# A change to a kernel

A Trainium2 kernel in raw Bass. Each change is traced through the code before it is run; then its result is given, and at the end why.

## The inputs

From the reference program:

~~~python
kernel_name = 'mk_vit_tower_postln_d1_tok_img768_r4_138674'
~~~

The reference program's inputs, by name, type and shape:

~~~text
x: float32 [8, 3, 512, 192]
L0_tok_freq_bands: float32 [6]
L0_tok_W: float32 [192, 6912]
L0_attn_w_qkv: float32 [576, 192]
L0_attn_b_qkv: float32 [576]
L0_attn_w_proj: float32 [192, 192]
L0_attn_b_proj: float32 [192]
L0_ffn_gate_w: float32 [8, 192]
L0_ffn_w13: float32 [8, 1024, 192]
L0_ffn_w2: float32 [8, 192, 512]
L0_ffn_norm_w: float32 [8, 192]
~~~

## The kernel

This version passes the check below. Parts that the changes do not touch are left out, as marked.

~~~python
from contextlib import ExitStack
import concourse.bass as bass
from concourse import mybir
F32 = mybir.dt.float32
F32R = mybir.dt.float32r
U32 = mybir.dt.uint32
ALU = mybir.AluOpType
ACT = mybir.ActivationFunctionType
AX = mybir.AxisListType
P = 128
BATCHES = 8
SEQ = 512
TILES = SEQ // P
TOKENS = BATCHES * SEQ
D = 192
HALF = D // 2
VALUES = 3 * D
BANDS = 6
XCHUNKS = 5
ANGLES = 4 * BANDS + BANDS // 2
KTILES = 2 * ANGLES
HEADS, HD = 12, 16
GROUPS = 6
# ... lines 24 to 28 left out
NOWHERE = 1 << 20
ROUND = 12582912.0
TWO_PI = 6.283185
# ... lines 32 to 45 stand in the diff
    n = ANGLES - A_FIRST
# ... lines 47 to 60 stand in the diff
    buf = nc.dram_tensor("slot_rows", (SLOTS, ROW), F32).ap()
    ybuf = nc.dram_tensor("pick_out", (TOKENS * TOPK, D), F32).ap()
    h1d = nc.dram_tensor("h1_rows", (BATCHES, P, TILES * D), F32).ap()
    with ExitStack() as keep:
        sb = lambda name, shape: keep.enter_context(nc.sbuf_tensor(name, shape, F32))
# ... lines 66 to 73 left out
def tok_attention(nc, x, fband, wtok, wqkv, wproj, gate, consts, spread, buf, ybuf, h1d, cst, gap_all, kept_all):
    with ExitStack() as ctx:
        sb = lambda name, shape, dt=F32: ctx.enter_context(nc.sbuf_tensor(name, shape, dt))
        ps = lambda name, shape: ctx.enter_context(nc.psum_tensor(name, shape, F32))
        sem = lambda name: ctx.enter_context(nc.semaphore(name))
        wk = sb("wk", [P, KTILES, D])
        fb = sb("fb", [P, 9])
        xt = sb("xt", [P, XCHUNKS, SEQ])
        turn = sb("turn", [P, RING_T, SEQ])
        frac = sb("frac", [P, RING_T, SEQ])
        feat = sb("feat", [P, RING_F, SEQ])
        h = sb("h", [P, TILES, D])
        hres = sb("hres", [P, TILES, D])
        hTh = sb("hTh", [P, 2, SEQ], F32R)
        hTl = sb("hTl", [HALF, 2, SEQ], F32R)
        h1T = sb("h1T", [HALF, 2, SEQ])
        wqh = sb("wqh", [HALF + 1, 2, 3 * D], F32R)
        wql = sb("wql", [HALF + 1, 2, 3 * D], F32R)
        spr = sb("spr", [HALF, 2, 3, 2, HALF], F32R)
        high = sb("high", [HALF, 2, 2, SEQ], F32R)
        low = sb("low", [HALF, 2, 2, SEQ], F32R)
# ... lines 95 to 101 stand in the diff
        wp = sb("wp", [P, QUADS, D])
        r = sb("r", [P, TILES, D])
        stats = sb("stats", [P, TILES, 6])
        mv = sb("mv", [P, TILES, 2])
        rstd = sb("rstd", [P, TILES])
        h1 = sb("h1", [P, TILES, D])
# ... lines 108 to 117 left out
        both = sb("both", [P, TILES, E])
# ... lines 119 to 122 left out
        base = sb("base", [P, TILES * TOPK])
        far = sb("far", [P, TILES * TOPK])
        sidx_f = sb("sidx_f", [P, TILES * TOPK])
# ... lines 126 to 133 stand in the diff
        x_in = [sem(f"x_in{c}") for c in range(XCHUNKS)]
        fills = sem("fills")
        filled = sem("filled")
        preset = sem("preset")
# ... lines 138 to 140 left out
        h_in, hres_in = sem("h_in"), sem("hres_in")
        full = sem("full")
        left = [sem(f"left{j}") for j in range(2)]
        parts_in = sem("parts_in")
# ... lines 145 to 151 stand in the diff
        h1_in, h1_saved, z_free = sem("h1_in"), sem("h1_saved"), sem("z_free")
        ss_in, rz_in = sem("ss_in"), sem("rz_in")
        picks_in, z_in = sem("picks_in"), sem("z_in")
# ... lines 155 to 160 left out
        ident = cst[:, C_ID:C_ID + P]
        wq_raw = z[0:HALF + 1, :, :, :].rearrange("p t k d -> p (t k d)")[:, 0:6 * D].rearrange("p (h n) -> p h n", h=2)
        spread_raw = [b[0:HALF, :, :].rearrange("p t d -> p (t d)")[:, 0:6 * HALF] for b in (r, h1)]
        block = ctx.enter_context(nc.Block())
        def following(make, bt, nxt):
            def ahead(a):
                if bt is not None and a + RING_T < ANGLES:
                    make(bt, a + RING_T)
                elif nxt is not None:
                    make(nxt, a + RING_T - ANGLES)
            return ahead
        def heads(u, s):
            return kx[0:HALF, 4 * u:4 * u + 4, :].rearrange("p (g s) n -> p g s n", s=2)[:, :, s, :]
        raw = tokacc[0:HALF, :, :].rearrange("p (g t) n -> p g (t n)", g=2)
        def filled_up(eng, i, u):
            p, n = place(i, u)
            eng.wait_ge(full, 2 * n + p + 1)
            return pair[p]
        def has_left(eng, i, u):
            p, n = place(i, u)
            eng.wait_ge(left[p], n + 2)
        @block.sync
        def _(sp):
# ... lines 184 to 198 left out
            for j in range(SLOTS // P // 20):
                sp.dma_start(rows[:, j * n:(j + 1) * n],
                             pr[:, :, :, :].rearrange("p a b s -> p (a b s)")[:, 0:n]).then_inc(filled, 16)
            rows = ybuf.rearrange("(p s) d -> p (s d)", p=P)
            n = QUADS * SEQ
            for j in range(8):
                sp.dma_start(rows[:, j * n:(j + 1) * n],
                             osb[:, :, :].rearrange("p q s -> p (q s)")).then_inc(filled, 16)
            def load_x(bt):
                for c in range(XCHUNKS):
                    last = min(6 * (c + 1), ANGLES)
                    sp.wait_ge(turn_in, (bt - 1) * ANGLES + last)
                    sp.wait_ge(frac_in, (bt - 1) * ANGLES + last)
                    sp.dma_start(xt[:, c, :], x[bass.ds(bt, 1), :, c, :].rearrange("a p s -> (a p) s")).then_inc(x_in[c], 16)
            def save_h1(j):
                sp.wait_ge(h1_in, j + 1)
                sp.dma_start(h1d[bass.ds(j, 1)].rearrange("a p n -> (a p) n"),
                             h1[:, :, :].rearrange("p t d -> p (t d)")).then_inc(h1_saved, 16)
# ... lines 217 to 224 left out
        def _(dve):
            def band(a):
                return (a // BANDS, a % BANDS) if a < 4 * BANDS else (4, BANDS + a - 4 * BANDS)
            def turns(bt, a):
# ... lines 229 to 233 left out
                nc.vector.tensor_scalar(turn[:, a % RING_T, :], xt[:, c, :], fb[:, f:f + 1], ROUND,
                                        ALU.mult, ALU.add).then_inc(turn_in, 1)
            def angle(bt, a):
# ... lines 237 to 239 left out
                dve.wait_ge(turn_in, bt * ANGLES + a + 1)
                dve.wait_ge(frac_in, bt * ANGLES + a + 1)
                nc.vector.scalar_tensor_tensor(out=frac[:, s, :], in0=turn[:, s, :], scalar=ROUND,
                                               in1=frac[:, s, :], op0=ALU.subtract,
                                               op1=ALU.subtract).then_inc(sine_arg, 1)
                if a + 1 < ANGLES:
                    turns(bt, a + 1)
# ... lines 247 to 256 stand in the diff
                    nc.vector.tensor_copy(high[:, 1, :, :], raw).then_inc(khigh_in, 1)
                dve.wait_ge(khigh_in if w else qhigh_in, bt + 1)
                nc.vector.tensor_tensor(low[:, w, :, :], raw, high[:, w, :, :].bitcast(F32),
                                        ALU.subtract).then_inc(low_in, 1)
            def normalise(i, q):
                dve.wait_ge(osb_in, i * QUADS + q + 1)
                dve.sem_inc(alone, 1)
                nc.vector.stream_shuffle(den[:, :], osb[:, q, :], [16 + m % 16 for m in range(32)]).then_inc(norm_step, 1)
                dve.wait_ge(norm_step, i * NORM_STEPS + 2 * q + 1)
                nc.vector.reciprocal(den[:, :], den[:, :]).then_inc(norm_step, 1)
                dve.wait_ge(norm_step, i * NORM_STEPS + 2 * q + 2)
                nc.vector.tensor_tensor(osb[:, q, :], osb[:, q, :], den[:, :], ALU.mult).then_inc(onorm_in, 1)
                dve.wait_ge(onorm_in, i * QUADS + q + 1)
            def tail(j, i, u0, ahead):
# ... lines 271 to 276 left out
                p = filled_up(dve, i, u0)
                dve.wait_ge(hres_in, j + 1)
                nc.vector.tensor_tensor(r[:, :, :], p[:, :, :].rearrange("p b (t n) -> p (b t) n", n=256)[:, :, 0:D],
                                        hres[:, :, :], ALU.add).then_inc(left[place(i, u0)[0]], 1)
                has_left(dve, i, u0)
# ... lines 282 to 292 left out
                for t in range(TILES):
                    last = nc.vector.tensor_scalar(h1[:, t, :], r[:, t, :], mv[:, t, 0:1], rstd[:, t:t + 1],
                                                   ALU.subtract, ALU.mult)
                last.then_inc(h1_in, 1)
                p = filled_up(dve, i, u0 + 1)
                nc.vector.tensor_copy(h1T[:, :, :], p[0:HALF, :, :]).then_inc(left[place(i, u0 + 1)[0]], 1)
# ... lines 299 to 302 left out
                for t in range(TILES):
                    nc.vector.tensor_scalar(z[:, t, :, 0:D], h1[:, t, :].unsqueeze(1).to_broadcast([P, TOPK, D]),
                                            rz[:, t:t + 1], 2.0, ALU.mult, ALU.mult)
# ... lines 306 to 308 left out
                step(nc.vector.tensor_scalar(dst[:, :], dst[:, :], float(SEQ * TOPK), None, ALU.add))
                p = filled_up(dve, i, u0 + 2)
                nc.vector.tensor_copy(lg[:, :, :], p[:, 0, 0:TILES * E].rearrange("p (t e) -> p t e", e=E)
                                      ).then_inc(left[place(i, u0 + 2)[0]], 1)
                has_left(dve, i, u0 + 2)
# ... lines 314 to 322 left out
                step(nc.vector.tensor_tensor(gap_all[:, bass.ds(j * TILES, TILES)],
                                             mx8[:, :, 1], mx8[:, :, 0], ALU.subtract))
                after_step()
                step(nc.vector.tensor_tensor(
                    oh[:, :, :], cst[:, C_IOTA:C_IOTA + E].unsqueeze(1).to_broadcast([P, TILES * TOPK, E]),
                    idx[:, :].unsqueeze(2).to_broadcast([P, TILES * TOPK, E]), ALU.is_equal))
# ... lines 329 to 338 left out
                p = filled_up(dve, i, u0 + 3)
                nc.vector.tensor_copy(posx[:, :, :], p[:, 0, 0:TILES * E].rearrange("p (t e) -> p t e", e=E)
                                      ).then_inc(left[place(i, u0 + 3)[0]], 1)
                has_left(dve, i, u0 + 3)
                step(nc.vector.tensor_copy(run[:, 0, :], run[:, TILES, :]))
                step(nc.vector.tensor_tensor(
                    sel[:, :, :].rearrange("p (t k) e -> p t k e", k=TOPK), ohk,
                    posx[:, :, :].unsqueeze(2).to_broadcast([P, TILES, TOPK, E]), ALU.mult))
                step(nc.vector.tensor_scalar(base[:, :], idx[:, :], float(CAP), None, ALU.mult))
                after_step()
                step(nc.vector.tensor_reduce(pos[:, :], sel[:, :, :], AX.X, ALU.add))
                after_step()
                step(nc.vector.tensor_scalar(far[:, :], pos[:, :], float(CAP), float(SLOTS), ALU.is_ge, ALU.mult))
# ... lines 352 to 361 left out
            def attention(i, bt, nxt, has_tail=True):
                ahead = following(angle, bt, nxt)
                for u in range(QS, P_UNITS):
                    if u < KS and (u - QS) % 2:
                        p = filled_up(dve, i, u)
                        nc.vector.tensor_copy(qx[0:HALF, 2 * (u - QS):2 * (u - QS) + 2, :], p[0:HALF, :, :]
                                              ).then_inc(left[place(i, u)[0]], 1)
                    if u >= KS:
                        p = filled_up(dve, i, u)
                        dve.wait_ge(kx_in, i * 3 + u - KS + 1)
                        nc.vector.tensor_scalar(heads(u - KS, 1), p[0:HALF, :, :], cst[0:HALF, C_MASK + 1:C_MASK + 2],
                                                None, ALU.mult).then_inc(left[place(i, u)[0]], 1)
                    if u == QS + 1 and has_tail:
                        normalise(i - 1, QUADS - 1)
                    for a in P_ANGLES.get(u, []):
                        ahead(a)
                if has_tail:
                    tail(i - 1, i, P_UNITS, ahead)
                else:
# ... lines 381 to 404 stand in the diff
            dve.wait_ge(fills, 2)
            nc.vector.memset(pr[:, :, :, :].rearrange("p a b s -> p (a b s)")[:, 0:20 * ROW]
                             .rearrange("p (s d) -> p s d", d=ROW)[:, :, D].bitcast(U32), NOWHERE).then_inc(fills, 1)
            dve.sem_inc(left[0], 1)
            dve.sem_inc(left[1], 1)
            dve.sem_inc(h1_saved, 16)
            dve.wait_ge(fband_in, 16)
            for a in range(ANGLES):
                angle(0, a)
# ... lines 414 to 420 stand in the diff
                        nc.vector.tensor_copy(hTh[HALF:P, 0, :], cst[HALF:P, C_ONE:C_ONE + 1].to_broadcast([P - HALF, SEQ]))
                        nc.vector.tensor_copy(dst[:, :], cst[:, C_DST:C_DST + TILES * TOPK])
                    hd = a - 8
                    nc.vector.tensor_copy(kx[HALF:P, hd, :],
                                          cst[HALF:P, C_ID + HALF + hd:C_ID + HALF + hd + 1].to_broadcast([P - HALF, SEQ])
                                          ).then_inc(preset, 1)
            dve.wait_ge(parts_in, 1)
            nc.vector.tensor_tensor(wql[:, :, :], wq_raw, wqh[:, :, :].bitcast(F32), ALU.subtract).then_inc(preset, 1)
# ... lines 429 to 436 stand in the diff
            with dve.Fori(1, BATCHES - 2) as i:
                attention(i, i + 1, i + 2)
            attention(BATCHES - 2, BATCHES - 1, None)
            attention(BATCHES - 1, None, None)
            normalise(BATCHES - 1, QUADS - 1)
            tail(BATCHES - 1, BATCHES - 1, UNITS - 1, following(angle, None, None))
        @block.scalar
        def _(act):
            def product(bt, a):
                c, f = (a // BANDS, a % BANDS) if a < 4 * BANDS else (4, BANDS + a - 4 * BANDS)
                if a % BANDS == 0:
# ... lines 448 to 450 left out
                nc.scalar.activation(frac[:, a % RING_T, :], xt[:, c, :], ACT.Copy,
                                     scale=fb[:, f:f + 1]).then_inc(frac_in, 1)
            def features(bt, a, more=True):
                s = a % RING_T
                act.wait_ge(sine_arg, bt * ANGLES + a + 1)
                act.wait_ge(feat_free, bt * KTILES + 2 * a + 1)
                nc.scalar.activation(feat[:, 2 * a % RING_F, :], frac[:, s, :], ACT.Sin,
                                     scale=-TWO_PI).then_inc(feat_in, 1)
                act.wait_ge(cosine_arg, bt * ANGLES + a + 1)
                act.wait_ge(feat_free, bt * KTILES + 2 * a + 2)
                nc.scalar.activation(feat[:, (2 * a + 1) % RING_F, :], turn[:, s, :], ACT.Sin,
                                     bias=cst[:, C_HPI:C_HPI + 1], scale=-TWO_PI).then_inc(feat_in, 1)
                if a + RING_T < ANGLES:
                    product(bt, a + RING_T)
                elif more:
                    product(bt + 1, a + RING_T - ANGLES)
            def embedding_leaves(bt):
                act.wait_ge(feat_free, bt * KTILES + KTILES + RING_F)
                if not isinstance(bt, int):
                    act.wait_ge(hres_in, bt)
                elif bt > 0:
                    act.wait_ge(hres_in, bt)
                nc.scalar.activation(h[:, :, :], tokacc[:, :, 0:D], ACT.Copy).then_inc(h_in, 1)
            def tail(j, ahead):
                for a in T_ANGLES[0]:
                    ahead(a)
                act.wait_ge(h1_in, j + 1)
                act.wait_ge(z_free, j + 1)
                for t in range(TILES):
                    last = nc.scalar.activation(z[:, t, 0, 0:D], h1[:, t, :], ACT.Square, accum_out=ss[:, t:t + 1])
                last.then_inc(ss_in, 1)
# ... lines 482 to 500 stand in the diff
                        nc.scalar.activation(qx[0:HALF, 2 * (u - QS):2 * (u - QS) + 2, :], p[0:HALF, :, :], ACT.Copy
                                             ).then_inc(left[place(i, u)[0]], 1)
                    if u >= KS:
                        p = filled_up(act, i, u)
                        nc.scalar.activation(heads(u - KS, 0), p[0:HALF, :, :], ACT.Copy,
                                             scale=cst[0:HALF, C_MASK:C_MASK + 1]).then_inc(kx_in, 1)
                    for a in P_ANGLES.get(u, []):
                        ahead(a)
                if has_tail:
                    tail(i - 1, ahead)
# ... lines 511 to 530 stand in the diff
                        u = ub + 2 * n + j
                        p = filled_up(act, i, u)
                        nc.scalar.activation(pr[:, n % 2, 2 * j:2 * j + 2, :], p[:, :, :], ACT.Exp,
                                             scale=HD ** -0.5).then_inc(left[place(i, u)[0]], 1)
# ... lines 535 to 543 left out
            for a in range(ANGLES):
                features(0, a)
                if a == 12:
                    act.wait_ge(loaded, 16 * 5)
                    nc.scalar.activation(wqh[:, :, :], wq_raw, ACT.Copy).then_inc(parts_in, 1)
                    for w in range(2):
# ... lines 550 to 557 stand in the diff
            act.wait_ge(filled, 16 * 12)
            act.wait_ge(preset, PRESETS)
# ... lines 560 to 564 left out
            tail(BATCHES - 1, following(features, None, None))
        @block.tensor
        def _(pe):
            def embed(bt, a):
# ... lines 569 to 575 stand in the diff
                        last = nc.tensor.matmul(tokacc[:, t, 0:D], feat[:, kt % RING_F, t * P:(t + 1) * P],
                                                wk[:, kt, :], start=(kt == 0 and t % 2 == 0),
                                                stop=(kt == KTILES - 1), skip_group_check=True)
                    last.then_inc(feat_free, 1)
            def pair_free(i, u):
# ... lines 581 to 592 stand in the diff
                p = pair_free(i, u0)
                for t in range(TILES):
                    for q in range(QUADS):
                        last = nc.tensor.matmul(p[:, t // 2, (t % 2) * 256:(t % 2) * 256 + D],
                                                osb[:, q, t * P:(t + 1) * P], wp[:, q, :],
                                                start=(q == 0), stop=(q == QUADS - 1))
                last.then_inc(full, 1)
# ... lines 600 to 606 stand in the diff
                p = pair_free(i, u0 + 2)
                for t in range(TILES):
                    for k in range(2):
                        last = nc.tensor.matmul(p[:, 0, t * E:(t + 1) * E], h1T[:, k, t * P:(t + 1) * P], gw[:, k, :],
                                                start=(k == 0), stop=(k == 1))
                last.then_inc(full, 1)
                for a in T_ANGLES[2]:
                    angle(a)
                pe.wait_ge(picks_in, j + 1)
                p = pair_free(i, u0 + 3)
                nc.tensor.matmul(p[:, 0, 0:TILES * E], cst[:, C_UP:C_UP + P],
                                 both[:, :, :].rearrange("p t e -> p (t e)"), start=True, stop=False)
                nc.tensor.matmul(p[:, 0, 0:TILES * E], cst[:, C_ONE:C_ONE + P],
                                 run[:, 0:TILES, :].rearrange("p t e -> p (t e)"), start=False, stop=True).then_inc(full, 1)
                for a in T_ANGLES[3]:
                    angle(a)
            terms = [(w, hh, k) for w, hh in ((wqh, hTh), (wql, hTh), (wqh, hTl)) for k in range(2)]
            rows_of = lambda hh, k: slice(0, HALF + 1 if k == 0 and hh is hTh else HALF)
            def products(bt, w, steps):
                for n in steps:
# ... lines 627 to 629 left out
                    if n == 0 and w:
                        pe.wait_ge(low_in, 2 * bt + w)
                    cols = slice(w * D + g * HALF, w * D + (g + 1) * HALF)
                    ins = nc.tensor.matmul(raw[:, g, :], ww[rows, k, cols], hh[rows, k, :],
# ... lines 634 to 649 stand in the diff
                    for s in range(2):
                        g = 2 * (u - first) + s
                        nc.tensor.matmul(p[0:HALF, s, :], spr[:, w, g % 3, 0, :], high[:, w, g // 3, :],
# ... lines 653 to 655 left out
                    last.then_inc(full, 1)
                    for a in P_ANGLES.get(u, []):
                        angle(a)
                if has_tail:
                    tail(i - 1, i, P_UNITS, bt)
                else:
                    for a in [a for gap in T_ANGLES for a in gap]:
                        angle(a)
# ... lines 664 to 674 stand in the diff
                    last.then_inc(full, 1)
# ... lines 676 to 689 stand in the diff
                    has_left(pe, i, ub + 2 * n + 1)
# ... lines 691 to 703 stand in the diff
                            hd = 4 * (n // TILES) + 2 * s + m
                            last = nc.tensor.matmul(p[:, m, :], kx[:, hd, t * P:(t + 1) * P], qx[:, hd // 2, :],
                                                    start=True, stop=True)
# ... lines 707 to 712 stand in the diff
            pe.sem_inc(feat_free, RING_F)
            pe.sem_inc(pr_free, 2)
            for a in range(ANGLES):
                embed(0, a)
            pe.wait_ge(loaded, 16 * 5)
            pe.wait_ge(parts_in, 3)
# ... lines 719 to 726 stand in the diff
            with pe.Fori(1, BATCHES - 1) as i:
                attention(i, i + 1)
            attention(BATCHES - 1, None)
            tail(BATCHES - 1, BATCHES - 1, UNITS - 1, None)
        @block.gpsimd
        def _(pool):
            nhalf = cst[:, C_NHALF:C_NHALF + TILES]
            def keep_h(i):
                pool.wait_ge(h_in, i + 1)
                pool.sem_inc(alone, 1)
                nc.gpsimd.tensor_copy(hres[:, :, :], h[:, :, :]).then_inc(hres_in, 1)
            def tail(j):
                pool.wait_ge(var_in, j + 1)
                pool.sem_inc(alone, 1)
                nc.gpsimd.tensor_scalar(rstd[:, :], mv[:, :, 1], 1e-5, None, ALU.add).then_inc(pool_step, 1)
                pool.wait_ge(pool_step, j * POOL_STEPS + 1)
                nc.gpsimd.tensor_tensor(rstd[:, :], rstd[:, :], nhalf, ALU.pow).then_inc(rstd_in, 1)
                pool.wait_ge(ss_in, j + 1)
                pool.sem_inc(alone, 1)
                nc.gpsimd.tensor_scalar(rz[:, :], ss[:, :], 4.0 / D, 1e-6, ALU.mult, ALU.add).then_inc(pool_step, 1)
                pool.wait_ge(pool_step, j * POOL_STEPS + 2)
                nc.gpsimd.tensor_tensor(rz[:, :], rz[:, :], nhalf, ALU.pow).then_inc(rz_in, 1)
# ... lines 749 to 764 left out
            with pool.Fori(1, BATCHES) as i:
                tail(i - 1)
                keep_h(i)
                scatter(i - 1)
            tail(BATCHES - 1)
            scatter(BATCHES - 1)
def experts(nc, nw, w13, w2, buf, ybuf, h1d, cst, h1_all, cw, gap_all, kept_all):
# ... lines 772 to 775 left out
    with ExitStack() as ctx:
        sb = lambda name, shape, dt=F32: ctx.enter_context(nc.sbuf_tensor(name, shape, dt))
        ps = lambda name, shape: ctx.enter_context(nc.psum_tensor(name, shape, F32))
        sem = lambda name: ctx.enter_context(nc.semaphore(name))
# ... lines 780 to 799 left out
        psT = [ps(f"psT{s}", [P, 2, GS]) for s in range(2)]
        psG = [ps(f"psG{c}", [P, 2, GS]) for c in range(CH)]
        psY = [ps(f"psY{s}", [P, 2, 256]) for s in range(2)]
# ... lines 803 to 815 left out
        ident = cst[:, C_ID:C_ID + P]
        block = ctx.enter_context(nc.Block())
        def following(ep, m, more):
            return (ep, m + 1) if m + 1 < PG else (ep + 1, 0) if more else None
        @block.sync
        def _(sp):
# ... lines 822 to 832 left out
            def pair(ep, first=False):
# ... lines 834 to 842 left out
            pair(0, first=True)
            with sp.Fori(1, E // 2) as ep:
                weights(ep, 0)
                pair(ep)
        @block.tensor
        def _(pe):
            def turn(ep, m):
                pe.wait_ge(z_got[m % NG], (ep * 2 + m // NG + 1) * 16)
                pe.wait_ge(zl_in, ep * PG + m + 1)
                for k in range(2):
                    for s in range(2):
                        last = nc.tensor.transpose(psT[m % 2][0:HALF, k, s * P:(s + 1) * P],
                                                   zin[m % NG][:, s, k * HALF:(k + 1) * HALF], ident)
# ... lines 856 to 880 left out
            def pair(ep, more, first=False):
                for m in range(PG):
                    nxt = following(ep, m, more)
# ... lines 884 to 891 left out
            pair(0, True, first=True)
            with pe.Fori(1, E // 2 - 1) as ep:
                pair(ep, True)
            pair(E // 2 - 1, False)
            output(E // 2 - 1, PG - 1)
        def pieces(p, scale):
            return [(w13r[p][:, k, :], w13h[p][:, k, :], w13l[p][:, k, :], scale[:, k, :]) for k in range(2)] + \
# ... lines 899 to 901 left out
        def _(act):
            def split(ep, p, x):
                raw, hi, _, scale = pieces(p, (nwp, nwq)[p])[x]
# ... lines 905 to 909 left out
                nc.scalar.activation(hi, raw, ACT.Copy, scale=scale).then_inc(wh_in, 1)
            def group(ep, m):
# ... lines 912 to 914 left out
                nc.scalar.activation(zh[m % 2][:, :, :], psT[m % 2][0:HALF, :, :], ACT.Copy).then_inc(zh_in, 1)
            def high(ep, m, c):
# ... lines 917 to 919 left out
                nc.scalar.activation(ah[m % 2][:, c, :], av[:, c, :], ACT.Copy).then_inc(ah_in, 1)
            def leave(ep, m):
# ... lines 922 to 924 left out
                nc.scalar.activation(ysb[m % 2][:, :, :], psY[m % 2][:, :, 0:D], ACT.Copy).then_inc(y_in, 1)
            def pair(ep, more, first=False):
                for m in range(PG):
                    nxt = following(ep, m, more)
# ... lines 929 to 942 left out
                    if m in SPLITS and (more or not SPLITS[m][0]):
# ... lines 944 to 950 left out
            pair(0, True, first=True)
            with act.Fori(1, E // 2 - 1) as ep:
                pair(ep, True)
            pair(E // 2 - 1, False)
            leave(E // 2 - 1, PG - 1)
        @block.vector
        def _(dve):
# ... lines 958 to 963 left out
            def split(ep, p, x):
                if x == 0:
                    scale_of(ep, p)
                raw, hi, lo, scale = pieces(p, (nwp, nwq)[p])[x]
                dve.wait_ge(wh_in, (2 * ep + p) * 3 + x + 1)
                nc.vector.scalar_tensor_tensor(out=lo, in0=raw, scalar=scale, in1=hi.bitcast(F32), op0=ALU.mult,
                                               op1=ALU.subtract).then_inc(wl_in, 1)
            def group(ep, m):
                dve.wait_ge(zh_in, ep * PG + m + 1)
                nc.vector.tensor_tensor(zl[m % 2][:, :, :], psT[m % 2][0:HALF, :, :], zh[m % 2][:, :, :].bitcast(F32),
                                        ALU.subtract).then_inc(zl_in, 1)
            def low(ep, m, c):
                dve.wait_ge(ah_in, (ep * PG + m) * CH + c + 1)
                nc.vector.tensor_tensor(al[m % 2][:, c, :], av[:, c, :], ah[m % 2][:, c, :].bitcast(F32),
                                        ALU.subtract).then_inc(al_in, 1)
            def pair(ep, more):
                for m in range(PG):
                    nxt = following(ep, m, more)
                    if nxt:
                        group(*nxt)
                    for c in range(CH):
# ... lines 985 to 988 left out
                        nc.vector.tensor_tensor(av[:, c, :], sg[:, c, :], psG[c][:, 1, :], ALU.mult).then_inc(av_in, 1)
# ... lines 990 to 994 left out
                    if m in SPLITS and (more or not SPLITS[m][0]):
# ... lines 996 to 1000 left out
            done = [0]
            def step(ins):
                done[0] += 1
                ins.then_inc(weight_step, 1)
                dve.wait_ge(weight_step, done[0])
# ... lines 1006 to 1009 left out
            step(nc.vector.tensor_tensor(cw[:, :, 0], total[:, :], kept[:, :, 0], ALU.mult))
            step(nc.vector.tensor_tensor(cw[:, :, 1], total[:, :], second[:, :], ALU.mult))
            step(nc.vector.tensor_tensor(cw[:, :, 1], cw[:, :, 1], kept[:, :, 1], ALU.mult))
# ... lines 1013 to 1018 left out
            pair(0, True)
            with dve.Fori(1, E // 2 - 1) as ep:
                pair(ep, True)
            pair(E // 2 - 1, False)
        @block.gpsimd
        def _(pool):
# ... lines 1025 to 1036 left out
            for t in range(NT):
                nc.gpsimd.tensor_scalar(h1_all[:, t, :], h1_all[:, t, :], keepw[:, t:t + 1], 1.0, ALU.mult, ALU.mult)
# ... lines 1039 to 1043 left out
def combine(nc, ybuf, out, cst, h1_all, cw):
    with ExitStack() as ctx:
        sb = lambda name, shape, dt=F32: ctx.enter_context(nc.sbuf_tensor(name, shape, dt))
        sem = lambda name: ctx.enter_context(nc.semaphore(name))
# ... lines 1048 to 1070 left out
        def _(dve):
            def normal(b):
                dve.wait_ge(rstd_in, b + 1)
                nc.vector.scalar_tensor_tensor(out=shift[:, b, :], in0=mv[:, b, :, 0], scalar=-1.0,
                                               in1=rstd[:, b, :], op0=ALU.mult, op1=ALU.mult).then_inc(shift_in, 1)
            for b in range(BATCHES):
# ... lines 1077 to 1081 left out
                for k in range(TOPK):
                    for t in range(TILES):
                        if k:
                            dve.wait_ge(sum_step, b * PER + n[0] - TILES + 1)
                        step(nc.vector.scalar_tensor_tensor(
                            out=r[:, b, t, :], in0=f[:, b, t, k, :], scalar=cw[:, b * TILES + t, k:k + 1],
                            in1=r[:, b, t, :] if k else h1_all[:, b * TILES + t, :], op0=ALU.mult, op1=ALU.add))
# ... lines 1089 to 1109 left out
        def _(act):
            for b in range(BATCHES):
                act.wait_ge(shift_in, b + 1)
                for t in range(TILES):
                    last = nc.scalar.activation(res[:, b, t, :], r[:, b, t, :], ACT.Identity,
                                                scale=rstd[:, b, t:t + 1], bias=shift[:, b, t:t + 1])
                last.then_inc(res_in, 1)
def _layout(x, L0_tok_freq_bands, L0_tok_W, L0_attn_w_qkv, L0_attn_b_qkv, L0_attn_w_proj, L0_attn_b_proj,
# ... lines 1118 to 1120 left out
    xv = np.asarray(x).reshape(BATCHES, SEQ, VALUES).transpose(0, 2, 1)
    xv = np.concatenate([xv, xv[:, 4 * P:]], axis=1).reshape(BATCHES, XCHUNKS, P, SEQ)
# ... lines 1123 to 1131 left out
    for n in range(ANGLES):
# ... lines 1133 to 1173 left out
def kernel(**inputs):
# ... lines 1175 to 1182 left out
    out = nc.dram_tensor("out_0_dram", (BATCHES, SEQ, D), _mybir.dt.float32, kind="ExternalOutput").ap()
# ... lines 1184 to 1186 left out
~~~

## The check

Each version is built for the chip and then run in the instruction-level simulator with its race detector on. The run must end, and the outputs must be finite and agree with the reference within bounds. A version can fail by a data race, a semaphore race, a deadlock, NaN or inf, wrong values, a read of memory that it has not written, or a refusal by the build. The simulator fills memory that was never written with NaN and refuses most reads of bytes that still belong to an earlier tile.

## Change 1, to the kernel above

~~~diff
--- before.py
+++ after.py
@@ -32,14 +32,16 @@
 HALF_PI = 1.5707963
 RING_F, RING_T = 6, 3
 WPIECES = 9
-P_UNITS, TAIL_UNITS, A_UNITS, B_UNITS = 7, 4, 24, 24
-QS, KS = 1, 4
-A_TURN = 19
-Q_STEPS = {u: range(4 * (u - 21), 4 * (u - 20)) for u in range(21, 24)}
-K_STEPS = {n: range(3 * (n - 3), 3 * (n - 2)) for n in range(3, 7)}
-UNITS = P_UNITS + TAIL_UNITS + A_UNITS + 1 + B_UNITS
+P_UNITS, TAIL_UNITS, A_UNITS, B_UNITS = 6, 4, 24, 24
+QS, KS = 0, 3
+UNITS = P_UNITS + TAIL_UNITS + A_UNITS + B_UNITS
 NPV = QUADS * TILES
-P_ANGLES = {1: [0], 3: [1], 5: [2], 6: [3, 4]}
+EARLY = 8
+ROWS_AT, A_TURN = 18, 19
+Q_STEPS = {u: range(4 * (u - 20), 4 * (u - 19)) for u in range(20, 23)}
+K_STEPS = {0: range(0, 4), 1: range(4, 8), 2: range(8, 10), 3: range(10, 12)}
+LATE_ROWS_AT = 1
+P_ANGLES = {0: [0], 2: [1], 4: [2], 5: [3, 4]}
 T_ANGLES = [[5, 6, 7], [8], [9], []]
 A_FIRST, A_SPREAD = 10, 17
 def a_angles(u):
@@ -47,14 +49,12 @@
     return [] if u >= A_SPREAD else [A_FIRST + k for k in range(u * n // A_SPREAD, (u + 1) * n // A_SPREAD)]
 def place(i, u):
     if isinstance(i, int) and i == 0:
-        return (1 + u) % 2, (1 + u) // 2
-    return (u + 1) % 2, UNITS // 2 * i + (1 - TAIL_UNITS + u) // 2
+        return u % 2, u // 2
+    return u % 2, UNITS // 2 * i + (u - TAIL_UNITS) // 2
 def first_a(i):
     return P_UNITS + (0 if isinstance(i, int) and i == 0 else TAIL_UNITS)
-def a_unit(i, u, more):
-    return first_a(i) + u + (1 if more and u >= A_TURN else 0)
-def first_b(i, more):
-    return first_a(i) + A_UNITS + (1 if more else 0)
+def first_b(i):
+    return first_a(i) + A_UNITS
 C_ID, C_UP, C_ONE, C_IOTA, C_MASK, C_HPI, C_NHALF, C_DST = 0, 128, 256, 384, 392, 394, 395, 399
 C_ALL = 407
 def build(nc, x, fband, wtok, wqkv, wproj, gate, nw, w13, w2, consts, spread, out):
@@ -95,7 +95,7 @@
         qx = sb("qx", [P, GROUPS, SEQ], F32R)
         kx = sb("kx", [P, HEADS, SEQ], F32R)
         v = sb("v", [P, TILES, HEADS, 32])
-        mx = sb("mx", [P, TILES, 32])
+        mx = [sb(f"mx{x}", [P, TILES, 32]) for x in range(2)]
         pr = sb("pr", [P, 2, 4, SEQ])
         osb = sb("osb", [P, QUADS, SEQ])
         den = sb("den", [P, SEQ])
@@ -126,8 +126,9 @@
         sidx = sb("sidx", [P, TILES * TOPK], U32)
         tokacc = ps("tokacc", [P, TILES, 256])
         pair = [ps(f"pair{j}", [P, 2, 512]) for j in range(2)]
-        psO = ps("psO", [P, 512])
-        psM = ps("psM", [P, 512])
+        side = ps("side", [P, 2, 512])
+        psO = side[:, 0, :]
+        psM = side[:, 1, :]
         loaded = sem("loaded")
         fband_in, const_in = sem("fband_in"), sem("const_in")
         wk_in = [sem(f"wk_in{j}") for j in range(WPIECES)]
@@ -145,7 +146,9 @@
         raw_full, low_in = sem("raw_full"), sem("low_in")
         qhigh_in, khigh_in = sem("qhigh_in"), sem("khigh_in")
         kx_in, hTh_in = sem("kx_in"), sem("hTh_in")
-        mrow_full, mrow_in, mrest_in = sem("mrow_full"), sem("mrow_in"), sem("mrest_in")
+        mrow_full, mrow_in = sem("mrow_full"), sem("mrow_in")
+        mdup_in, mlate_full, mlate_in = sem("mdup_in"), sem("mlate_full"), sem("mlate_in")
+        hT_full, hTl_in, v_full, v_in = sem("hT_full"), sem("hTl_in"), sem("v_full"), sem("v_in")
         pr_free = sem("pr_free")
         osb_in, onorm_in = sem("osb_in"), sem("onorm_in")
         var_in, rstd_in = sem("var_in"), sem("rstd_in")
@@ -247,10 +250,10 @@
                 dve.wait_ge(sine_arg, bt * ANGLES + a + 1)
                 nc.vector.tensor_scalar(turn[:, s, :].bitcast(U32), frac[:, s, :].bitcast(U32), 0x7FFFFFFF, None,
                                         ALU.bitwise_and).then_inc(cosine_arg, 1)
-            def transposed(bt, p, pl):
+            def transposed(bt):
                 dve.wait_ge(hTh_in, bt + 1)
-                nc.vector.tensor_tensor(hTl[:, :, :], p[0:HALF, :, :], hTh[0:HALF, :, :].bitcast(F32),
-                                        ALU.subtract).then_inc(left[pl], 1)
+                nc.vector.tensor_tensor(hTl[:, :, :], side[0:HALF, :, :], hTh[0:HALF, :, :].bitcast(F32),
+                                        ALU.subtract).then_inc(hTl_in, 1)
             def split(bt, w):
                 if w:
                     dve.wait_ge(raw_full, 2 * bt + 2)
@@ -381,24 +384,27 @@
                     for a in [a for gap in T_ANGLES for a in gap]:
                         ahead(a)
                 for u in range(A_UNITS):
-                    if u == A_TURN and bt is not None:
-                        w = first_a(i) + A_TURN
-                        transposed(bt, filled_up(dve, i, w), place(i, w)[0])
                     hd, t = u // 2, 2 * (u % 2)
-                    w = a_unit(i, u, bt is not None)
-                    p = filled_up(dve, i, w)
-                    nc.vector.tensor_reduce(mx[:, t:t + 2, hd], p[:, :, :], AX.X, ALU.max
-                                            ).then_inc(left[place(i, w)[0]], 1)
+                    p = filled_up(dve, i, first_a(i) + u)
+                    nc.vector.tensor_reduce(mx[hd >= EARLY][:, t:t + 2, hd], p[:, :, :], AX.X, ALU.max
+                                            ).then_inc(left[place(i, first_a(i) + u)[0]], 1)
                     for a in a_angles(u):
                         ahead(a)
+                    if u == A_TURN and bt is not None:
+                        transposed(bt)
+                    if u == A_TURN + 1:
+                        dve.wait_ge(mrow_in, i + 1)
+                        nc.vector.tensor_copy(qx[HALF:P, 2:4, :], qx[HALF:P, 0, :].bitcast(F32).unsqueeze(1)
+                                              .to_broadcast([P - HALF, 2, SEQ])).then_inc(mdup_in, 1)
                 if bt is not None:
                     split(bt, 0)
-                dve.wait_ge(mrow_in, i + 1)
-                nc.vector.tensor_copy(qx[HALF:P, 2:GROUPS, :], qx[HALF:P, 0, :].bitcast(F32).unsqueeze(1)
-                                      .to_broadcast([P - HALF, GROUPS - 2, SEQ])).then_inc(mrest_in, 1)
-                normalise(i, 0)
+                dve.wait_ge(mlate_full, i + 1)
+                nc.vector.tensor_scalar(qx[HALF:P, 4:GROUPS, :],
+                                        psM[HALF:P, :].unsqueeze(1).to_broadcast([P - HALF, GROUPS - 4, SEQ]),
+                                        -1.0, None, ALU.mult).then_inc(mlate_in, 1)
                 if bt is not None:
                     split(bt, 1)
+                normalise(i, 0)
                 normalise(i, 1)
             nc.vector.memset(pr[:, :, :, :], 0.0).then_inc(fills, 1)
             nc.vector.memset(osb[:, :, :], 0.0).then_inc(fills, 1)
@@ -414,7 +420,8 @@
                 if a == 6:
                     nc.vector.memset(v[:, :, :, :], 1.0)
                     nc.vector.memset(run[:, 0, :], 0.0)
-                    nc.vector.memset(mx[:, :, :], 0.0).then_inc(preset, 1)
+                    nc.vector.memset(mx[0][:, :, :], 0.0)
+                    nc.vector.memset(mx[1][:, :, :], 0.0).then_inc(preset, 1)
                 if a >= 8 and a < 8 + HEADS:
                     if a == 8:
                         dve.wait_ge(const_in, 16)
@@ -429,8 +436,7 @@
             dve.wait_ge(preset, PRESETS)
             for a in range(RING_T):
                 angle(1, a)
-            dve.wait_ge(full, 1)
-            transposed(0, pair[0], 0)
+            transposed(0)
             split(0, 0)
             split(0, 1)
             attention(0, 1, 2, has_tail=False)
@@ -482,19 +488,20 @@
                 for gap in T_ANGLES[1:]:
                     for a in gap:
                         ahead(a)
-            def turned(bt, p):
-                nc.scalar.activation(hTh[0:HALF, :, :], p[0:HALF, :, :], ACT.Copy).then_inc(hTh_in, 1)
+            def turned(bt):
+                act.wait_ge(hT_full, bt + 1)
+                nc.scalar.activation(hTh[0:HALF, :, :], side[0:HALF, :, :], ACT.Copy).then_inc(hTh_in, 1)
             def q_high(bt):
                 act.wait_ge(raw_full, 2 * bt + 1)
                 nc.scalar.activation(high[:, 0, :, :], raw, ACT.Copy).then_inc(qhigh_in, 1)
             def attention(i, bt, nxt, has_tail=True):
                 ahead = following(lambda n, a: features(n, a, nxt is not None), bt, nxt)
-                p = filled_up(act, i, 0)
+                act.wait_ge(v_full, i + 1)
                 for x in range(2):
                     last = nc.scalar.activation(v[:, 2 * x:2 * x + 2, :, 0:HD],
-                                                p[:, x, :].rearrange("p (t n) -> p t n", n=256)[:, :, 0:D]
+                                                tokacc[:, 2 * x:2 * x + 2, 0:D]
                                                 .rearrange("p t (h d) -> p t h d", d=HD), ACT.Copy)
-                last.then_inc(left[place(i, 0)[0]], 1)
+                last.then_inc(v_in, 1)
                 for u in range(QS, P_UNITS):
                     if u < KS and (u - QS) % 2 == 0:
                         p = filled_up(act, i, u)
@@ -511,20 +518,23 @@
                 else:
                     for a in [a for gap in T_ANGLES for a in gap]:
                         ahead(a)
+                def early_rows():
+                    act.wait_ge(mrow_full, i + 1)
+                    nc.scalar.activation(qx[HALF:P, 0:2, :], psM[HALF:P, :].unsqueeze(1).to_broadcast([P - HALF, 2, SEQ]),
+                                         ACT.Copy, scale=-1.0).then_inc(mrow_in, 1)
                 for u in range(A_UNITS):
                     for a in a_angles(u):
+                        if a == ANGLES - 1 and bt is not None:
+                            embedding_leaves(bt)
                         ahead(a)
+                early_rows()
                 if bt is not None:
-                    embedding_leaves(bt)
-                    turned(bt, filled_up(act, i, first_a(i) + A_TURN))
+                    turned(bt)
                     q_high(bt)
-                act.wait_ge(mrow_full, i + 1)
-                nc.scalar.activation(qx[HALF:P, 0:2, :], psM[HALF:P, :].unsqueeze(1).to_broadcast([P - HALF, 2, SEQ]),
-                                     ACT.Copy, scale=-1.0).then_inc(mrow_in, 1)
                 def leave(q):
                     act.wait_ge(pr_free, i * NPV + TILES * (q + 1) + 2)
-                    nc.scalar.activation(osb[:, q, :], psO[:, :], ACT.Copy).then_inc(osb_in, 1)
-                ub = first_b(i, bt is not None)
+                    nc.scalar.activation(osb[:, q, :], psO, ACT.Copy).then_inc(osb_in, 1)
+                ub = first_b(i)
                 for n in range(NPV):
                     act.wait_ge(pr_free, i * NPV + n + 1)
                     for j in range(2):
@@ -550,8 +560,7 @@
                         nc.scalar.activation(spr[:, w, :, :, :].rearrange("p j h n -> p (j h n)"), spread_raw[w],
                                              ACT.Copy).then_inc(parts_in, 1)
             embedding_leaves(0)
-            act.wait_ge(full, 1)
-            turned(0, pair[0])
+            turned(0)
             for a in range(RING_T):
                 features(1, a)
             q_high(0)
@@ -569,7 +578,7 @@
                 for kt in (2 * a, 2 * a + 1):
                     pe.wait_ge(feat_in, bt * KTILES + kt + 1)
                     if kt == 0 and not (isinstance(bt, int) and bt == 0):
-                        pe.wait_ge(h_in, bt)
+                        pe.wait_ge(v_in, bt)
                     if isinstance(bt, int) and bt == 0 and kt % (KTILES // WPIECES) == 0:
                         pe.wait_ge(wk_in[kt // (KTILES // WPIECES)], 16)
                     for t in range(TILES):
@@ -581,12 +590,12 @@
                 p, n = place(i, u)
                 pe.wait_ge(left[p], n + 1)
                 return pair[p]
-            def transposes(src, p):
+            def transposes(src, p, done):
                 for k in range(2):
                     for t in range(TILES):
                         last = nc.tensor.transpose(p[0:HALF, k, t * P:(t + 1) * P],
                                                    src[:, t, k * HALF:(k + 1) * HALF], ident)
-                last.then_inc(full, 1)
+                last.then_inc(done, 1)
             def tail(j, i, u0, bt):
                 angle = lambda a: bt is not None and embed(bt, a)
                 pe.wait_ge(onorm_in, j * QUADS + QUADS)
@@ -600,7 +609,7 @@
                 for a in T_ANGLES[0]:
                     angle(a)
                 pe.wait_ge(h1_in, j + 1)
-                transposes(h1, pair_free(i, u0 + 1))
+                transposes(h1, pair_free(i, u0 + 1), full)
                 for a in T_ANGLES[1]:
                     angle(a)
                 has_left(pe, i, u0 + 1)
@@ -634,16 +643,19 @@
                                            start=(x == 0), stop=(x == 5))
                     if n == 11:
                         ins.then_inc(raw_full, 1)
+            def maxima_rows(x, done):
+                for t in range(TILES):
+                    last = nc.tensor.matmul(side[HALF:P, 1, t * P:(t + 1) * P], mx[x][:, t, :], ident, start=True, stop=True)
+                last.then_inc(done, 1)
             def attention(i, bt, has_tail=True):
                 angle = lambda a: bt is not None and embed(bt, a)
-                p = pair_free(i, 0)
+                pe.wait_ge(low_in, 2 * i + 2)
                 for t in range(TILES):
                     for n, (ww, hh, k) in enumerate(terms):
-                        last = nc.tensor.matmul(p[:, t // 2, (t % 2) * 256:(t % 2) * 256 + D],
+                        last = nc.tensor.matmul(tokacc[:, t, 0:D],
                                                 hh[rows_of(hh, k), k, t * P:(t + 1) * P],
                                                 ww[rows_of(hh, k), k, 2 * D:3 * D], start=(n == 0), stop=(n == 5))
-                last.then_inc(full, 1)
-                pe.wait_ge(low_in, 2 * i + 2)
+                last.then_inc(v_full, 1)
                 for u in range(QS, P_UNITS):
                     w, first = (0, QS) if u < KS else (1, KS)
                     p = pair_free(i, u)
@@ -664,11 +676,15 @@
                 has_left(pe, i, P_UNITS - 2)
                 has_left(pe, i, P_UNITS - 1)
                 for u in range(A_UNITS):
+                    if u == ROWS_AT:
+                        has_left(pe, i, first_a(i) + 2 * EARLY - 2)
+                        has_left(pe, i, first_a(i) + 2 * EARLY - 1)
+                        maxima_rows(0, mrow_full)
                     if u == A_TURN and bt is not None:
                         pe.wait_ge(h_in, bt + 1)
-                        transposes(h, pair_free(i, first_a(i) + u))
+                        transposes(h, side, hT_full)
                     hd, t = u // 2, 2 * (u % 2)
-                    p = pair_free(i, a_unit(i, u, bt is not None))
+                    p = pair_free(i, first_a(i) + u)
                     for s in range(2):
                         last = nc.tensor.matmul(p[:, s, :], qx[0:HALF, hd // 2, (t + s) * P:(t + s + 1) * P],
                                                 kx[0:HALF, hd, :], start=True, stop=True)
@@ -676,14 +692,10 @@
                     for a in a_angles(u):
                         angle(a)
                     if u in Q_STEPS and bt is not None:
-                        has_left(pe, i, first_a(i) + A_TURN)
+                        pe.wait_ge(hTl_in, bt + 1)
                         products(bt, 0, Q_STEPS[u])
-                has_left(pe, i, a_unit(i, A_UNITS - 1, bt is not None))
-                for t in range(TILES):
-                    last = nc.tensor.matmul(psM[HALF:P, t * P:(t + 1) * P], mx[:, t, :], ident, start=True, stop=True)
-                last.then_inc(mrow_full, 1)
                 pe.wait_ge(mrow_in, i + 1)
-                ub = first_b(i, bt is not None)
+                ub = first_b(i)
                 def weigh(n):
                     q, t = n // TILES, n % TILES
                     has_left(pe, i, ub + 2 * n)
@@ -691,13 +703,15 @@
                     if t == 0 and not (isinstance(i, int) and i * QUADS + q == 0):
                         pe.wait_ge(osb_in, i * QUADS + q)
                     for j in range(4):
-                        last = nc.tensor.matmul(psO[32 * j:32 * j + 32, :], v[:, t, 4 * q + j, :], pr[:, n % 2, j, :],
+                        last = nc.tensor.matmul(side[32 * j:32 * j + 32, 0, :], v[:, t, 4 * q + j, :], pr[:, n % 2, j, :],
                                                 start=(t == 0), stop=(t == TILES - 1))
                     last.then_inc(pr_free, 1)
                 for n in range(NPV):
                     t = n % TILES
                     if n == TILES:
-                        pe.wait_ge(mrest_in, i + 1)
+                        pe.wait_ge(mdup_in, i + 1)
+                    if n == 2 * TILES:
+                        pe.wait_ge(mlate_in, i + 1)
                     for s in range(2):
                         p = pair_free(i, ub + 2 * n + s)
                         for m in range(2):
@@ -707,6 +721,11 @@
                         last.then_inc(full, 1)
                     if n in K_STEPS and bt is not None:
                         products(bt, 1, K_STEPS[n])
+                    if n == LATE_ROWS_AT:
+                        pe.wait_ge(mrow_in, i + 1)
+                        has_left(pe, i, ub - 2)
+                        has_left(pe, i, ub - 1)
+                        maxima_rows(1, mlate_full)
                     if n:
                         weigh(n - 1)
                 weigh(NPV - 1)
@@ -719,8 +738,8 @@
             pe.wait_ge(const_in, 16)
             pe.wait_ge(preset, PRESETS)
             pe.wait_ge(h_in, 1)
-            transposes(h, pair[0])
-            pe.wait_ge(left[0], 2)
+            transposes(h, side, hT_full)
+            pe.wait_ge(hTl_in, 1)
             products(0, 0, range(12))
             products(0, 1, range(12))
             attention(0, 1, has_tail=False)
~~~

### Trace

1. The hunks, in order.
   - Constants: `P_UNITS` 7 to 6, `QS, KS` to 0 and 3, `UNITS` loses its `+ 1`, so 60 becomes 58. New `EARLY`, `ROWS_AT`, `LATE_ROWS_AT`, new step tables.
   - `place`, `first_b`; `a_unit` is removed.
   - `mx` becomes two buffers. `psO` and `psM` become halves of `side` (two banks).
   - Semaphores: `mrest_in` goes; `mdup_in`, `mlate_full`, `mlate_in`, `hT_full`, `hTl_in`, `v_full`, `v_in` arrive.
   - Vector: `transposed` reads `side`; maxima are copied in two parts; `split(bt, 1)` moves ahead of `normalise(i, 0)`; two memsets of `mx`.
   - Scalar: `turned` reads `side`; V is read from `tokacc`; `embedding_leaves` moves before the last `ahead`; `early_rows`.
   - Tensor: `embed` waits on `v_in`; `transposes` takes a target and a semaphore; V goes to `tokacc`; early and late `maxima_rows`; new waits in the B loop.

2. PSUM space. `tokacc` is 4·256·4 = 4 KiB, two banks; each `pair` is two banks; `side` is two. The total is eight banks, as before. `mx` grows by 512 bytes. Closed.

3. Does `embedding_leaves(bt)` before `ahead(26)` deadlock? It waits `feat_free >= bt*54 + 60`, which is all 54 embeds plus the initial 6. `ahead(a)` makes angle a+3, so features for angle 26 of `bt` come from `ahead(23)`, already issued; `ahead(26)` makes angle 2 of the next batch. `a_angles` gives one angle for each u in 0..16, and PE embeds 26 at u = 16. `features` of the next batch's angle 2 needs the same count in any case. Closed.

4. The handover in the A loop. PE at u = 18 has waited for units 14 and 15 of A (`hd` 7), writes partitions 96..127 of bank 1 of `side` and raises `mrow_full`. At u = 19 it waits `h_in` and transposes into partitions 0..95. ACT runs `early_rows`, then `turned`. DVE at u = 19 waits `hTh_in`, reads `side`, raises `hTl_in`; at u = 20 it waits `mrow_in`. PE at u = 20 sends its A matmuls before it waits `hTl_in`. No cycle. ACT's read of `psM` is in quadrant 3 and the transposes are in quadrants 0 to 2; the Trainium skill's PSUM page says different quadrants of one bank may be accessed together. Closed.

5. Is the late `psM` read safe? PE at n = 1 waits `mrow_in` and `has_left` for `ub - 2`, `ub - 1` (the last A units), then writes; DVE waits `mlate_full`, reads bank 1, raises `mlate_in`; PE waits that at n = 8, before heads 8..11 (`qx` columns 4, 5). Heads 4..7 wait `mdup_in` at n = 4. `mx[0]` is next written by DVE after its `mrow_in` wait, and `mx[1]` after `mlate_full`. `psO` is in bank 0, so ACT's `leave` and DVE's read use different banks. Closed.

6. `tokacc` as V target: PE waits `low_in >= 2*i + 2`, so DVE has read `raw`. Each tile t runs its six terms to the end before the next tile's `start`, so clearing the bank's bits harms nothing. ACT raises `v_in` to i+1, and `embed(bt)` with bt = i+1 waits `v_in >= bt`. Closed.

7. B against split: `split(bt, 1)` waits `raw_full >= 2*bt + 2`, raised at n = 3 by `K_STEPS`. K step 0 waits `low_in >= 2*bt + 1`, which `split(bt, 0)` gives first. PE needs nothing from DVE's `normalise` before that. Closed.

8. Unit numbers. Batch 0 has no tail: P 0..5, A 6..29, B 30..53, so 27 units on each pair. Batch 1 begins with n = 29 + (0 − 4)//2 = 27 on pair 0. Batch 1 uses 0..57; unit 57 has n = 29 + 26 = 55, and batch 2 starts with n = 58 − 2 = 56. Consecutive batches fit. Before the change, units of a full batch were 0..59, one of them the turn unit.

9. The last batch and its tail. The call lines are not in the diff: `tail(BATCHES - 1, BATCHES - 1, UNITS - 1, following(angle, None, None))` on DVE and `tail(BATCHES - 1, BATCHES - 1, UNITS - 1, None)` on PE. In the old code the last batch had `bt` None and no turn unit: `first_b` was 7 + 4 + 24 = 35, B ran 35..58, and 59 = `UNITS - 1` was the next free unit. Now `first_b(7)` = 6 + 4 + 24 = 34, and B has 24 units, 34..57. `UNITS - 1` is 57. Does the tail reuse the number of the last B unit?

10. It does. `place(7, 57)` is p = 1, n = 203 + 53//2 = 229. DVE's `filled_up` waits `full >= 2*229 + 1 + 1 = 460`. Only pair units now raise `full`, once each, since the transposes of `h` raise `hT_full` and V raises `v_full`. The count after B unit 57 is 54 + 7·58 = 460. So the scores of the last B unit meet the wait, and the projection would raise 461.

11. Does anything else hold DVE back? Its last other waits before the read are `onorm_in` in `normalise(7, QUADS - 1)` and `hres_in >= 8`, the latter met by an early `keep_h`. Lines 271 to 276 are left out. PE's projection waits `onorm_in >= 7*QUADS + QUADS`, the same event that frees DVE. PE's `pair_free(7, 57)` waits `left[1] >= 230`, long met. So after `onorm_in` PE writes `pair[1]` with 12 matmuls, while DVE goes on to `tensor_tensor(r, p[...], hres)` over both banks of `pair[1]`. No printed wait orders that read after those writes.

12. Do later counts turn this into a hang first? PE's next unit, 58, has p = 0, n = 230, needs `left[0] >= 231`: initial 1 plus 230 leaves, met. DVE for 58 needs `full >= 461`, which the projection itself already gives, so `h1T` is also copied early. Every `full` wait in this tail is one too low, so each is met rather than stuck. The first harm is the unordered read.

13. Weighing. The new `side` handover, the V target and the split maxima all close. The off-by-one in the final tail, left behind when `UNITS` lost its `+ 1`, is met on every schedule: DVE reads `pair[1]` against TensorE writes to the same banks. Finite wrong values would follow from the same race, but the race detector should see the unordered accesses first. The forecast is a data race on `pair[1]` in the last tail.

Verdict before the run: it fails with a data race (chance of passing: 4 in 100).

### Result

The version failed with a data race.

~~~text
PsumBankConflict: PSUM bank conflict (core 0): DVE READ(pair1) and the earlier PE WRITE(pair1) both use PSUM bank 4, partitions 0-31, and nothing orders them: the earlier instruction is PE instruction #3798 and engine DVE is only synchronized with PE instructions through #3794.
Prior Instruction I-5718 :  PE Matmult out=[dt.float32@pair1_set+256:[[1024, 128], [1, 192]]] in=[dt.float32@wp_set:[[576, 128], [1, 192]], dt.float32@osb_set+128:[[1536, 128], [1, 128]]] start_tensor_calc=True stop_tensor_calc=False tile_size=(128, 128) tile_position=(0, 0) 
Current Instruction I-1934 : DVE TensorTensor wait:S[hres_in]>=8 out=[dt.float32@r_set:[[768, 128], [1, 768]]] in=[dt.float32@pair1_set:[[1024, 128], [256, 4], [1, 192]], dt.float32@hres_set:[[768, 128], [1, 768]]] op=AluOpType.add  update:S[left1]++1
~~~

## Trying a fix

Steps 9 to 12 hold. The message's PE write at `pair1_set+256` is the projection's `t` = 1, `q` = 0. DVE's `left1` increment is unit 57, whose wait for 460 B's last scores meet. Both final tails must start at 58, `UNITS`.

~~~diff
--- before.py
+++ after.py
@@ -446,5 +446,5 @@
             attention(BATCHES - 1, None, None)
             normalise(BATCHES - 1, QUADS - 1)
-            tail(BATCHES - 1, BATCHES - 1, UNITS - 1, following(angle, None, None))
+            tail(BATCHES - 1, BATCHES - 1, UNITS, following(angle, None, None))
         @block.scalar
         def _(act):
@@ -747,5 +747,5 @@
                 attention(i, i + 1)
             attention(BATCHES - 1, None)
-            tail(BATCHES - 1, BATCHES - 1, UNITS - 1, None)
+            tail(BATCHES - 1, BATCHES - 1, UNITS, None)
         @block.gpsimd
         def _(pool):
~~~

`place(7, 58)` gives pair 0 and n = 230, so DVE waits `full` >= 461, which only the projection raises. PE needs `left[0]` >= 231, met by 1 initial increment and 230 leaves. Units 59 to 61 follow one for one, and both engines change together, so neither hangs. No space is added. The run had already reached the last tail, which leaves little for a hidden fault beyond left-out lines or a later phase. A pass is likely. Chance of passing: 91 in 100.

The patched version passed the check.

The pass confirms that DVE's wait for 461 orders its read after the projection, with no deadlock or later failure in the simulator; the patched version was not run on a chip. The patch cures the fault at both calls. It gives up no part of the change and adds only the order that the data needs. The two edits were run together, so neither is proven alone.

## Why change 1 failed

The deciding rule comes from the code: `full` counts one per unit, so a wait orders a reader only if its unit number has not been used already. Before the change `UNITS` was 60 and counted a turn unit that the last batch lacked. Its B units ran 35..58, and `UNITS - 1` = 59 was free.

A chip would likely be harmed (not run): the Trainium skill's PSUM page says a TensorE write and a VectorE read on one bank and quadrant at once raise `PSUM_COLLISION` and mostly give wrong data. By the code, a read ahead of the projection would take the scores of the last B unit.

The trace in hindsight. The trace's forecast of a data race was right. Steps 9 and 10 decided it, and they hold.

Step 11 noted that the lines after `def tail` on DVE are left out. The message settles that doubt: nothing there orders DVE behind the reported write. Step 12's early `h1T` copy was not reached, but it follows from the same shift: 461 for unit 58 against the 462 that the `h1` transposes raise. The patch shifts all four tail units, so the patched version does not have it. Step 13's finite wrong values remain a guess. The patched version's pass supports the closings of steps 3 to 7 in the simulator only.

To carry over. When a change adds, removes or renumbers units in a scheme that derives buffers and semaphore counts from unit numbers, recompute every unit number passed in unchanged calls, above all in the epilogue, and compare its wait with the count already reached.
